# A change to a kernel

A Trainium2 kernel in raw Bass for eight cores. Each change is traced through the code before it is run; then its result is given, and at the end why.

## The inputs

From the reference program:

~~~python
kernel_name = 'mk_macaron_d1_jaxref_1024_391525'
def setup_inputs(seed: int = 0):
    np.random.seed(seed)
    _w = jnp.asarray
    def _L0_attn_setup():
        import jax, jax.numpy as jnp
        import numpy as np
        H = 16
        WIN = 256
        key = jax.random.key(seed)
        k1, k2, k3, k4 = jax.random.split(key, 4)
        B, N, C = (2, 4096, 1024)
        x = jax.random.normal(k1, (B, N, C), dtype=jnp.float32)
        w_qkv = jax.random.normal(k2, (C, 3 * C), dtype=jnp.float32) * 0.02
        w_proj = jax.random.normal(k3, (C, C), dtype=jnp.float32) * 0.02
        b_proj = jax.random.normal(k4, (C,), dtype=jnp.float32) * 0.02
        return {'x': x, 'w_qkv': w_qkv, 'w_proj': w_proj, 'b_proj': b_proj}
    _L0_attn_in = _L0_attn_setup()
    def _L0_ffn_setup():
        import jax, jax.numpy as jnp
        import numpy as np
        B, S, H, E = (4, 2048, 1024, 8)
        key = jax.random.key(seed)
        k1, k2, k3 = jax.random.split(key, 3)
        scale_w = 1.0 / np.sqrt(H)
        return {'x': jax.random.normal(k1, (B, S, H), dtype=jnp.float32), 'router_w': jax.random.normal(k2, (H, E), dtype=jnp.float32) * scale_w, 'router_b': jnp.zeros((E,), dtype=jnp.float32), 'expert_w': jax.random.normal(k3, (E, H, H), dtype=jnp.float32) * scale_w, 'expert_b': jnp.zeros((E, H), dtype=jnp.float32)}
    _L0_ffn_in = _L0_ffn_setup()
    _d = {
        "L0_attn_x": _L0_attn_in["x"],
        "L0_attn_w_qkv": _L0_attn_in["w_qkv"],
        "L0_attn_w_proj": _L0_attn_in["w_proj"],
        "L0_attn_b_proj": _L0_attn_in["b_proj"],
        "L0_ffn_router_w": _L0_ffn_in["router_w"],
        "L0_ffn_router_b": _L0_ffn_in["router_b"],
        "L0_ffn_expert_w": _L0_ffn_in["expert_w"],
        "L0_ffn_expert_b": _L0_ffn_in["expert_b"],
    }
    _x0 = _d["L0_attn_x"]
    _d["L0_attn_x"] = jax.random.normal(jax.random.fold_in(jax.random.key(seed), 1), (32, 2048, 1024), dtype=_x0.dtype)
    del _x0
    return _d
~~~

## The kernel

This version passes the check below. Parts that the changes do not touch are left out, as marked.

~~~python
import numpy as np
import concourse.bass as bass
import concourse.mybir as mybir
from concourse.bass_utils import run_bass_kernel_spmd
F32 = mybir.dt.float32
BF16 = mybir.dt.bfloat16
U32 = mybir.dt.uint32
I32 = mybir.dt.int32
AF = mybir.ActivationFunctionType
ALU = mybir.AluOpType
AX = mybir.AxisListType
B_TOT, S, DM = 32, 2048, 1024
H, DH = 16, 64
NCORE = 8
NSEQ = B_TOT // NCORE
NB = S // 128
NBLK = NSEQ * NB
KC = DM // 128
NE = 8
EPS = 1e-5
NT = NSEQ * S
BAT = 4
NBAT = NBLK // BAT
NPAGE = NBLK + NE - 1
FAR = 1.0e9
LAG = 3
TURN = 2
R_XA = 5
R_XNA = 12
U0, U1 = -20, 4 * NBLK + 27
def chunks_of(b):
    return [c for c in range(3) if 0 <= b % NB + c - 1 < NB]
# ... lines 33 to 41 left out
        for kind, at in (("t2", -18), ("t3", 11)):
# ... lines 43 to 53 left out
        for half, at in ((0, LAG + 4), (1, LAG + 5)):
# ... lines 55 to 57 left out
def by_dve(kind, which):
    return kind in ("proj", "lg", "rk", "t", "t2", "t3")
UNITS = fill_units()
PARTS = {p: i for i, p in enumerate(
    [(26, "P"), (27, "P"), (28, "P"), (28, "X"), (28, "Y"), (30, "P"), (31, "P"), (32, "P"), (32, "X"), (32, "Y"),
     (33, "P"), (33, "X"), (33, "Y"), (34, "P"), (35, "P"), (36, "P"), (36, "X")])}
UNIT_AT = {(kind, which): i for i, (_, _, kind, which) in enumerate(UNITS)}
BY_ACT = [0]
BY_DVE = [0]
# ... lines 67 to 69 left out
STEP_UNITS = {(u, at): [] for u in range(U0, U1) for at in range(2)}
for _i, _x in enumerate(UNITS):
    STEP_UNITS[_x[0], _x[1]].append(_i)
NUNIT = 3
def unit_bank(i):
    return 5 + i % NUNIT
class Queue:
    def __init__(self, eng):
        self.e = eng
        self.seen = {}
    def wait_ge(self, sem, n):
        if n > self.seen.get(sem.name, 0):
            self.e.wait_ge(sem, n)
            self.seen[sem.name] = n
    def landed(self, sems, i):
        if i >= 0:
            self.wait_ge(sems[i % len(sems)], 16 * (i // len(sems) + 1))
    def landed_upto(self, sems, n):
        for j in range(len(sems)):
            done = len(range(j, n, len(sems)))
            self.wait_ge(sems[j], 16 * done)
class K:
    pass
def unit_done(q, k, kind, which):
    q.wait_ge(k.s_u, UNIT_AT[kind, which] + 1)
def unit_out(q, k, i):
    _, _, kind, which = UNITS[i]
    if by_dve(kind, which):
        q.wait_ge(k.s_ud, BY_DVE[i] + 1)
    else:
        q.wait_ge(k.s_ua, BY_ACT[i] + 1)
def const_layout():
    at, out = 0, {}
    for name, n in (("desc", BAT * NE), ("tri", 72), ("p128", 1), ("evec", NE), ("eps", 1), ("none", NPAGE), ("tok", 2 * NBLK),
                    ("ln2", 1), ("zero", 1)):
        out[name] = (at, at + n)
        at += n
    return out, at
CONST, NCONST = const_layout()
def build_nc():
    nc = bass.Bass("TRN2", target_bir_lowering=False)
    k = K()
    k.x_d = nc.dram_tensor("x", [NT, DM], F32, kind="ExternalInput").ap()
    k.y_d = nc.dram_tensor("y", [NT + 512, DM], F32, kind="ExternalOutput").ap()
    k.wqkv_d = nc.dram_tensor("wqkv", [128, KC, 3 * DM], F32, kind="ExternalInput").ap()
    k.wproj_d = nc.dram_tensor("wproj", [128, KC, DM], F32, kind="ExternalInput").ap()
    k.bproj_d = nc.dram_tensor("bproj", [1, DM], F32, kind="ExternalInput").ap()
    k.rw_d = nc.dram_tensor("rw", [128, KC, NE], F32, kind="ExternalInput").ap()
    k.rb_d = nc.dram_tensor("rb", [1, NE], F32, kind="ExternalInput").ap()
    k.ew_d = nc.dram_tensor("ew", [16, 128, NE, 512], F32, kind="ExternalInput").ap()
    k.eb_d = nc.dram_tensor("eb", [2, NE * 512], F32, kind="ExternalInput").ap()
    k.cf_d = nc.dram_tensor("cf", [128, NCONST], F32, kind="ExternalInput").ap()
    k.cb_d = nc.dram_tensor("cb", [128, 640], BF16, kind="ExternalInput").ap()
    k.xs_d = nc.dram_tensor("xs", [NPAGE * 128, DM], BF16, kind="ExternalOutput").ap()
    k.ys_d = nc.dram_tensor("ys", [NPAGE * 128, DM], BF16, kind="ExternalOutput").ap()
    k.x2_d = nc.dram_tensor("x2", [NT + 512, DM], BF16, kind="ExternalOutput").ap()
    k.meta_d = nc.dram_tensor("meta", [NPAGE * 128, 2], F32, kind="ExternalOutput").ap()
    k.wkc_d = nc.dram_tensor("wkc", [16, 128, NE * 512], BF16, kind="ExternalOutput").ap()
    k.ebc_d = nc.dram_tensor("ebc", [2, 128, NE * 512], BF16, kind="ExternalOutput").ap()
    k.tab_d = nc.dram_tensor("tab", [2, 128], U32, kind="ExternalOutput").ap()
    held = []
    def sb(name, shape, dtype):
        t = nc.sbuf_tensor(name, shape, dtype)
        held.append(t)
        return t.__enter__()
    def drop(n):
        while len(held) > n:
            held.pop().__exit__(None, None, None)
    def sem(name):
        s = nc.semaphore(name)
        held.append(s)
        return s.__enter__()
    def sems(name, n):
        return [sem(f"{name}{i}") for i in range(n)]
    k.cf = sb("cf_sb", [128, NCONST], F32)
    k.cb = sb("cb_sb", [128, 640], BF16)
    k.rw = sb("rw_sb", [128, KC, NE], BF16)
    k.rb = sb("rb_sb", [128, NE], F32)
# ... lines 148 to 174 left out
    k.lim = sb("lim", [128, NE], F32)
    k.cur = sb("cur", [128, NE], F32)
    k.lc = sb("lc", [128, NE], F32)
    k.nxt = sb("nxt", [128, 1], F32)
    k.te = sb("te", [128, NE], F32)
    k.tf = sb("tf", [128, 1], F32)
    k.nmin = sb("nmin", [128, 4, 4], F32)
    k.sums = sb("sums", [128, 4, 4], F32)
    k.rec = sb("rec", [128, 4, 4], F32)
    k.meta = sb("meta_sb", [128, NBLK, 2], F32)
    k.mz = sb("meta_zero", [128, 2 * NPAGE], F32)
    shared = len(held)
    k.wk = [sb(f"wk{i}", [128, NE * 512], BF16) for i in range(16)]
    k.eb = [sb(f"eb{i}_sb", [128, NE * 512], BF16) for i in range(2)]
    experts = len(held)
    k.xa = sb("xa", [128, R_XA, DM], F32)
    k.xna = sb("xna", [128, R_XNA, DM], BF16)
    k.xnaT = sb("xnaT", [128, 2, KC, 128], BF16)
    drop(experts)
    k.xpg = sb("xpg", [128, 3, DM], BF16)
    k.xsT = sb("xsT", [128, 2, KC, 128], BF16)
    both = len(held)
    k.yst = sb("yst", [128, 3, DM], BF16)
    drop(both)
    k.x2g = sb("x2g", [128, 4, DM], BF16)
    k.z = sb("z", [128, 3, DM], F32)
    k.yo = sb("yo", [128, 3, DM], F32)
    k.mt = sb("mt", [128, NPAGE, 2], F32)
    k.me = sb("me", [128, NPAGE], F32)
    k.ix = sb("ix", [128, NPAGE], U32)
    drop(shared)
    k.wqk = sb("wqk", [128, KC, 2 * DM], BF16)
    k.wv = sb("wv", [128, KC, DM], BF16)
    k.xnT = sb("xnT", [128, 2, KC, 256], BF16)
    k.wp = sb("wp", [128, KC, DM], BF16)
    k.kT = sb("kT", [128, KC, 6 * 128], BF16)
    k.qT = sb("qT", [128, KC, 6 * 128], BF16)
    k.v = sb("vtok", [128, 8, DM], BF16)
    k.p = sb("p", [128, 4, 4 * 384], BF16)
    k.pT = sb("pT", [128, 4, 12, 128], BF16)
    k.aT = sb("aT", [128, 2, KC, 128], BF16)
    k.xn2 = sb("xn2", [128, 2, DM], BF16)
    k.x1 = sb("x1", [128, 8, DM], BF16)
    k.ysg = sb("ysg", [128, 2, DM], BF16)
    k.xb = sb("xb", [128, 2, DM], F32)
    k.xn3 = sb("xn3", [128, 8, DM], BF16)
    k.xn3T = sb("xn3T", [128, 2, KC, 128], BF16)
    drop(shared)
    ps = nc.psum_tensor("PS", [128, 4096], F32)
    held.append(ps)
    k.ps = ps.__enter__()
    drop(len(held) - 1)
    pt = nc.psum_tensor("PT", [128, 8192], BF16)
    held.append(pt)
    k.pt = pt.__enter__()
    k.s_c = sems("const", 5)
    k.s_eb = sems("expert_bias", 2)
    k.s_wk = sems("expert_w", 16)
    k.s_wb = sems("attn_w", 4)
    k.s_xa = sems("xa_in", R_XA)
    k.s_tp = sem("xa_turned")
    k.s_xe = sem("xa_T")
    k.s_sc = [sems("scatterA", R_XNA), sems("scatterC", 8)]
    k.s_xpg = sems("page_in", 3)
    k.s_pgT = sem("page_turned")
    k.s_pge = sem("page_evicted")
    k.s_ys = sems("ys_out", 3)
    k.s_tab = sems("tab", 4)
    k.s_g = sems("ysg_in", 2)
    k.s_xb = sems("xb_in", 2)
    k.s_x2o = sems("x2_out", 4)
    k.s_mz = sem("meta_zero")
    k.s_mzo = sem("meta_cleared")
    k.s_ms = sems("meta_out", 8)
    k.s_mt = sems("meta_in", 3)
    k.s_wc = sems("expert_copy", 18)
    k.s_x2g = sems("x2_gathered", 4)
    k.s_ix = sem("page_tokens")
    k.s_z = sem("x2_with_bias")
    k.s_y = sems("y_out", 3)
    k.s_mv = sems("ln_stats", 3)
    k.s_inv = sems("ln_inv", 3)
    k.s_xn = sems("ln_done", 3)
    k.s_lg = sem("logits")
    k.s_ls = sem("logits_shifted")
    k.s_ex = sem("router_exp")
# ... lines 261 to 266 left out
    k.s_bias = sem("bias_added")
    k.s_x1 = sem("x1")
    k.s_xbp = sem("x1_bproj")
    k.s_u = sem("unit")
# ... lines 271 to 276 left out
    k.s_pn = sem("p_normed")
    k.s_pv = sem("pv")
    k.s_at = sem("aT")
    with nc.Block() as block:
        block.tensor(lambda e: tensor_program(Queue(e), k))
# ... lines 282 to 284 left out
        block.sync(lambda e: sync_program(Queue(e), k))
    drop(0)
    return nc
def bank(k, i, off=0, width=512):
    return k.ps[:, 512 * i + off:512 * i + off + width]
def cf(k, name, p=128):
    a, b = CONST[name]
    return k.cf[0:p, a:b]
def logit_cols(m):
    return 512 * (m % 2)
def rank_cols(m):
    return 512 * (2 + m % 2)
GROUPS = [(0, 8), (8, 40), (40, NPAGE)]
class ExpertOffsets:
    def __init__(self, eng):
        self.e = eng
        self.reg = eng.alloc_register("expert")
    def load(self, entry):
        self.e.reg_load(self.reg, entry)
        return self.e.snap(self.reg, min_val=0, max_val=(NE - 1) * 512)
    def give_back(self, v, aps):
        for ap in aps:
            self.e.free_register(bass.RegisterHandle(self.e.lower_ap(ap).regref, self.e.engine))
        self.e.free_register(self.e.lower_val(v * 2))
        self.e.free_register(v.val)
def tensor_program(q, k):
    t = q.e
    def logits(b, src, at):
        for kk in range(KC):
            i = t.matmul(k.ps[:, at:at + NE], src[:, kk, :], k.rw[:, kk, :], start=(kk == 0), stop=(kk == KC - 1))
        return i
    def ranks(m, at):
        q.wait_ge(k.s_oh, m + 1)
        oh = k.oh[:, m % 2, :, :]
        tri, ones = k.cb[:, 0:128], k.cb[:, 128:256]
        for j in range(BAT + 1):
            out = k.ps[:, at + NE * j:at + NE * (j + 1)]
            if j < BAT:
                i = t.matmul(out, tri, oh[:, j, :], start=True, stop=(j == 0))
            for a in range(j):
                i = t.matmul(out, ones, oh[:, a, :], start=(a == 0 and j == BAT), stop=(a == j - 1))
        return i
    def turn_page(n):
        q.landed(k.s_xpg, n)
        q.wait_ge(k.s_pge, n - 1)
        for kk in range(KC):
            at = 1024 * (6 + n % 2) + 128 * kk
            m = t.transpose(k.pt[:, at:at + 128], k.xpg[:, n % 3, 128 * kk:128 * kk + 128], k.cb[:, 256:384])
        m.then_inc(k.s_pgT, 1)
    offsets = ExpertOffsets(t)
    def experts(c):
        q.landed(k.s_tab[2 * c + 1:2 * c + 2], 0)
        v = offsets.load(k.tabrow[0:1, c, 0:1])
        turn_page(c * NPAGE)
        for i in range(NPAGE):
            n = c * NPAGE + i
            if i + 1 < NPAGE:
                turn_page(n + 1)
            if i == 0:
                for j in range(16):
                    q.wait_ge(k.s_wk[j], 16 * (c + 1))
            q.wait_ge(k.s_pge, n + 1)
            q.wait_ge(k.s_bias, 2 * (n - 3) + 2)
            aps = [k.wk[j][:, bass.ds(v, 512)] for j in range(16)]
            ahead = None
            for kk in range(KC):
                for half in range(2):
                    m = t.matmul(bank(k, 2 * (n % 3) + half), k.xsT[:, n % 2, kk, :], aps[2 * kk + half],
                                 start=(kk == 0), stop=(kk == KC - 1))
                if kk == 3 and i + 1 < NPAGE:
                    ahead = offsets.load(k.tabrow[0:1, c, i + 1:i + 2])
            m.then_inc(k.s_xl, 1)
            offsets.give_back(v, aps)
            v = ahead
    def scores(u, pair):
        b, qd = u // 4, u % 4
        f = 2 * qd + pair
        ch = chunks_of(b)
        first = b + ch[0] - 1
        runs = []
        for j in range(len(ch)):
            at = (first + j) % 6
            if runs and runs[-1][0] + runs[-1][1] == at:
# ... lines 368 to 375 left out
        for at, n, j in runs:
            for sub in range(2):
                rows = slice(64 * sub, 64 * sub + 64)
                t.matmul(bank(k, 2 * pair + sub, 128 * j, 128 * n), k.qT[rows, f, 128 * (b % 6):128 * (b % 6) + 128],
                         k.kT[rows, f, 128 * at:128 * (at + n)], start=True, stop=False, skip_group_check=True)
        side = [j for j, c in enumerate(ch) if c != 1]
        w = 256 if len(side) == 2 else 128
        a = 384 if ch[0] == 0 else 512
        for sub in range(2):
            at = 512 * (2 * pair + sub) + 128 * side[0]
            out = bass.AP(k.ps, at, [[4096, 128], [256, w // 128], [1, 128]])
            m = t.matmul(out, k.cb[:, 256:384], k.cb[:, a:a + w], start=False, stop=True, skip_group_check=True)
        m.then_inc(k.s_s, 1)
    def unit(i):
        _, _, kind, which = UNITS[i]
        out = unit_bank(i)
        ident = k.cb[:, 256:384]
        if i >= NUNIT:
            unit_out(q, k, i - NUNIT)
        if kind == "t":
            old, pair = which
            n = 2 * len(chunks_of(old // 4))
            q.wait_ge(k.s_pn, old + 1)
            for j in range(n):
                at = 128 * (pair * n + j)
                m = t.transpose(k.pt[:, 1024 * out + 128 * j:1024 * out + 128 * j + 128], k.p[:, old % 4, at:at + 128], ident)
        elif kind == "t2":
            b = which[0]
            q.wait_ge(k.s_xn[1], b + 1)
            for j in range(KC):
                m = t.transpose(k.pt[:, 1024 * out + 128 * j:1024 * out + 128 * j + 128], k.xn2[:, b % 2, 128 * j:128 * j + 128], ident)
        elif kind == "t3":
            b = which[0]
            q.wait_ge(k.s_xn[2], b + 1)
            for j in range(KC):
                m = t.transpose(k.pt[:, 1024 * out + 128 * j:1024 * out + 128 * j + 128], k.xn3[:, b % 8, 128 * j:128 * j + 128], ident)
# ... lines 412 to 441 left out
    def pv(u):
# ... lines 443 to 447 left out
        for pair in range(2):
            for j, c in enumerate(ch):
                for sub in range(2):
                    h = 4 * qd + 2 * pair + sub
                    at = 512 * 4 + 256 * (u % 2) + 128 * pair
                    m = t.matmul(k.ps[64 * sub:64 * sub + 64, at:at + 128], k.v[:, (b + c - 1) % 8, 64 * h:64 * h + 64],
                                 k.pT[:, u % 4, (2 * pair + sub) * len(ch) + j, :],
                                 start=(j == 0), stop=(j == len(ch) - 1))
        m.then_inc(k.s_pv, 1)
    for i in range(5):
        q.landed(k.s_c[i:i + 1], 0)
    def turn_xa(b):
        q.wait_ge(k.s_xn[0], b + 1)
        q.wait_ge(k.s_xe, b - 1)
        for kk in range(KC):
            at = 1024 * (4 + b % 2) + 128 * kk
            m = t.transpose(k.pt[:, at:at + 128], k.xna[:, b % R_XNA, 128 * kk:128 * kk + 128], k.cb[:, 256:384])
        m.then_inc(k.s_tp, 1)
    for b in range(NBLK + 5):
# ... lines 467 to 472 left out
        if 1 <= b <= NBLK:
            q.wait_ge(k.s_xe, b)
            m, j = (b - 1) // BAT, (b - 1) % BAT
            if j == 0:
                q.wait_ge(k.s_rr, m - 1)
            logits(b - 1, k.xnaT[:, (b - 1) % 2, :, :], logit_cols(m) + NE * j).then_inc(k.s_lg, 1)
    experts(0)
    for u in range(U0, U1):
# ... lines 481 to 493 left out
def vector_program(q, k):
    v = q.e
    turn = [0]
    def stats(which, n, src, u=None):
        j = turn[0] = 1 - turn[0]
        v.bn_stats(k.mv6[:, j, 0:6], src[:, 0:512])
        v.bn_stats(k.mv6[:, j, 6:12], src[:, 512:1024])
        if u is not None:
            route_part(u, "Y")
        v.drain()
        q.wait_ge(k.s_inv[which] if which else k.s_xn[0], n - 1)
        v.bn_aggr(k.mva[:, which, n % 2, :], k.mv6[:, j, :]).then_inc(k.s_mv[which], 1)
    def norm(which, n, out, src):
        q.wait_ge(k.s_inv[which], n + 1)
        v.tensor_scalar(out, src, k.mva[:, which, n % 2, 0:1], k.inv[:, which, n % 2, :],
                        op0=ALU.subtract, op1=ALU.mult).then_inc(k.s_xn[which], 1)
    def route_reset():
        for x in (k.cnt, k.lim, k.cur, k.lc, k.nxt, k.te):
            v.memset(x[:, :], 0.0)
        v.drain()
    def bat(ap, n=BAT):
        p, f = ap.ap[0], ap.ap[-1]
        return bass.AP(ap.tensor, ap.offset, [list(p), [0, n], list(f)])
    def per(ap, n=NE):
        p, f = ap.ap[0], ap.ap[-1]
        return bass.AP(ap.tensor, ap.offset, [list(p), list(f), [0, n]])
    def choose(m, part):
        lg, oh = k.lg[:, m % 2, :, :], k.oh[:, m % 2, :, :]
        desc = cf(k, "desc")
        if part == 0:
            q.wait_ge(k.s_lg, BAT * (m + 1))
            q.wait_ge(k.s_ex, m - 1)
            at = logit_cols(m)
# ... lines 527 to 539 left out
    def place(m, part):
# ... lines 541 to 561 left out
        elif part == 6:
            v.tensor_tensor(k.dif[:, :], k.nb[:, 0:NE], k.lc[:, :], op=ALU.subtract)
            v.tensor_tensor(k.e8[:, 0, :], k.nb[:, 0:NE], k.ni[:, :], op=ALU.add)
            v.tensor_scalar(k.e8[:, 1, :], k.nb[:, 0:NE], cf(k, "p128"), None, op0=ALU.is_le)
            v.tensor_copy(k.nxt[:, :], k.nb[:, NE:NE + 1])
        elif part == 7:
# ... lines 568 to 587 left out
    def take_ranks(at):
        return v.tensor_tensor(k.rk[:, :, :], k.ps[:, at:at + (BAT + 1) * NE], bat(k.cnt[:, :], BAT + 1), op=ALU.add)
    def route1(m):
        for part in range(6):
            choose(m, part)
            if part < 5:
                v.drain()
    def route2(m):
        for part in range(13):
            place(m, part)
            if part < 12:
                v.drain()
    def route_part(u, where):
        for (r, at), part in PARTS.items():
            if at == where and (u - r) % 16 == 0 and 0 <= (u - r) // 16 < NBAT:
                m = NBAT + (u - r) // 16
                if part < 5:
                    choose(m, part + 1)
                else:
                    place(m, part - 4)
                return True
        return False
    def table(c):
        v.tensor_tensor(k.te[:, :], k.te[:, :], cf(k, "evec"), op=ALU.mult)
        v.drain()
        v.tensor_reduce(k.tf[:, :], k.te[:, :], axis=AX.X, op=ALU.add)
        v.drain()
        v.tensor_copy(k.tabcol[:, c:c + 1], k.tf[:, :]).then_inc(k.s_te, 1)
    offsets = ExpertOffsets(v)
    def bias(i):
        n = i
        at = offsets.load(k.tabrow[0:1, 0, i:i + 1])
        aps = [k.eb[half][:, bass.ds(at, 512)] for half in range(2)]
        q.wait_ge(k.s_xl, n + 1)
        q.landed(k.s_ys, n - 3)
        for half in range(2):
            v.tensor_tensor(k.yst[:, n % 3, 512 * half:512 * half + 512], bank(k, 2 * (n % 3) + half), aps[half],
                            op=ALU.add).then_inc(k.s_bias, 1)
        offsets.give_back(at, aps)
    def tokens(g):
        a, b = GROUPS[g]
        q.landed(k.s_mt[g:g + 1], 0)
        v.scalar_tensor_tensor(k.me[:, a:b], k.mt[:, a:b, 0], 0.5, cf(k, "none")[:, a:b], op0=ALU.is_le, op1=ALU.mult)
        v.drain()
        v.scalar_tensor_tensor(k.ix[:, a:b], k.mt[:, a:b, 0], -1.0, k.me[:, a:b], op0=ALU.add,
                               op1=ALU.add).then_inc(k.s_ix, 1)
    def gated_bias(i):
        at = offsets.load(k.tabrow[0:1, 1, i:i + 1])
        aps = [k.eb[half][:, bass.ds(at, 512)] for half in range(2)]
        q.landed(k.s_x2g, i)
        q.wait_ge(k.s_bias, 2 * (NPAGE + i - 3) + 2)
        for half in range(2):
            h = slice(512 * half, 512 * half + 512)
            m = v.scalar_tensor_tensor(k.z[:, i % 3, h], aps[half], k.mt[:, i, 1:2], k.x2g[:, i % 4, h],
                                       op0=ALU.mult, op1=ALU.add)
        m.then_inc(k.s_z, 1)
        offsets.give_back(at, aps)
    def finish(i):
        n = NPAGE + i
        q.wait_ge(k.s_xl, n + 1)
        q.wait_ge(k.s_z, i + 1)
        q.landed(k.s_y, i - 3)
        for half in range(2):
            h = slice(512 * half, 512 * half + 512)
            v.scalar_tensor_tensor(k.yo[:, i % 3, h], bank(k, 2 * (n % 3) + half), k.mt[:, i, 1:2], k.z[:, i % 3, h],
                                   op0=ALU.mult, op1=ALU.add).then_inc(k.s_bias, 1)
    def row_min(u, pair):
        w = 128 * len(chunks_of(u // 4))
        q.wait_ge(k.s_s, 2 * u + pair + 1)
        v.tensor_reduce(k.nmin[:, u % 4, 2 * pair:2 * pair + 2],
                        bass.AP(k.ps, 1024 * pair, [[4096, 128], [512, 2], [1, w]]),
                        axis=AX.X, op=ALU.min).then_inc(k.s_m, 1)
    def recip(u):
        q.wait_ge(k.s_e, 4 * u + 4)
        q.wait_ge(k.s_pn, u - 3)
        v.reciprocal(k.rec[:, u % 4, :], k.sums[:, u % 4, :]).then_inc(k.s_rc, 1)
        if route_part(u + 1, "P"):
            v.drain()
    def first_residual(b, u):
        q.landed(k.s_g, b)
        q.landed(k.s_xb, b)
        q.landed(k.s_x2o, b - 8)
        v.scalar_tensor_tensor(k.x1[:, b % 8, :], k.ysg[:, b % 2, :], k.gate[:, 0, b:b + 1], k.xb[:, b % 2, :],
                               op0=ALU.mult, op1=ALU.add).then_inc(k.s_x1, 1)
        route_part(u, "X")
        v.drain()
        stats(1, b, k.x1[:, b % 8, :], u)
    def evict(i):
        _, _, kind, which = UNITS[i]
        src = bank(k, unit_bank(i))
        q.wait_ge(k.s_u, i + 1)
        if kind == "t":
            old, pair = which
            n = 2 * len(chunks_of(old // 4))
            q.wait_ge(k.s_pv, old - 3)
            at = 1024 * unit_bank(i)
            m = v.tensor_copy(k.pT[:, old % 4, pair * n:pair * n + n, :], k.pt[:, at:at + 128 * n])
        elif kind == "t2":
            b = which[0]
            if b >= 4:
                unit_done(q, k, "qk", (b // 2 - 2, 7))
            at = 1024 * unit_bank(i)
            m = v.tensor_copy(k.xnT[:, b // 2 % 2, :, 128 * (b % 2):128 * (b % 2) + 128], k.pt[:, at:at + 1024])
        elif kind == "t3":
            b = which[0]
            if b >= 2:
# ... lines 694 to 710 left out
    def evict_all(u, at, last):
        for i in STEP_UNITS[u, at]:
            kind, which = UNITS[i][2:]
            if by_dve(kind, which) and (kind == "proj") == last:
                evict(i)
    def alone(u):
        for where in ("X", "Y"):
            route_part(u, where)
            v.drain()
# ... lines 720 to 775 left out
    table(1)
    q.wait_ge(k.s_eb[0], 32)
    q.wait_ge(k.s_eb[1], 32)
    q.landed(k.s_tab[3:4], 0)
    tokens(0)
# ... lines 781 to 788 left out
def scalar_program(q, k):
    a = q.e
    def ln_inv(which, n):
        j = n % 2
        q.wait_ge(k.s_mv[which], n + 1)
        a.activation(k.lnv[:, which, j, :], k.mva[:, which, j, 1:2], AF.Ln, bias=cf(k, "eps"), scale=1.0)
        a.drain()
        q.wait_ge(k.s_xn[which], n - 1)
        a.activation(k.inv[:, which, j, :], k.lnv[:, which, j, :], AF.Exp, bias=cf(k, "zero"),
                     scale=-0.5).then_inc(k.s_inv[which], 1)
    def norm0(b):
        j = b % 2
        a.activation(k.nmi[:, j, 0:1], k.mva[:, 0, j, 0:1], AF.Copy, bias=0.0, scale=-1.0)
        a.drain()
        a.activation(k.nmi[:, j, 1:2], k.nmi[:, j, 0:1], AF.Copy, bias=0.0, scale=k.inv[:, 0, j, :])
        a.drain()
        q.landed(k.s_sc[0], b - R_XNA)
        a.activation(k.xna[:, b % R_XNA, :], k.xa[:, b % R_XA, :], AF.Identity, bias=k.nmi[:, j, 1:2],
                     scale=k.inv[:, 0, j, :]).then_inc(k.s_xn[0], 1)
    def router_exp(m):
        q.wait_ge(k.s_ls, m + 1)
        q.wait_ge(k.s_rt, m - 1)
        a.activation(k.ex[:, m % 2, :, :], k.lg[:, m % 2, :, :], AF.Exp, bias=cf(k, "ln2"), scale=1.0).then_inc(k.s_ex, 1)
    def store_ys(i):
        n = i
        q.wait_ge(k.s_bias, 2 * n + 2)
        a.dma_start(k.ys_d[128 * i:128 * i + 128, :], k.yst[:, n % 3, :]).then_inc(k.s_ys[n % 3], 16)
    def exp(u, h):
        w = 128 * len(chunks_of(u // 4))
        q.wait_ge(k.s_m, 2 * u + h // 2 + 1)
        if u >= 4:
            unit_done(q, k, "t", (u - 4, 1))
        a.activation(k.p[:, u % 4, w * h:w * (h + 1)], bank(k, h, 0, w), AF.Exp, bias=k.nmin[:, u % 4, h:h + 1],
                     scale=-1.0, accum_out=k.sums[:, u % 4, h:h + 1]).then_inc(k.s_e, 1)
    def evict(i):
        _, _, kind, which = UNITS[i]
        src = bank(k, unit_bank(i))
        q.wait_ge(k.s_u, i + 1)
        if kind == "v":
            b, half = which
            q.wait_ge(k.s_pv, 4 * (b - 6))
            m = a.copy(k.v[:, b % 8, 512 * half:512 * half + 512], src)
        else:
            g, j = which
            f = 2 * (j // 2)
            at = 256 * (g % 3)
            if j % 2 == 0:
                m = a.activation(k.qT[:, f:f + 2, at:at + 256], src, AF.Copy, bias=0.0, scale=-0.125)
            else:
                m = a.copy(k.kT[:, f:f + 2, at:at + 256], src)
        m.then_inc(k.s_ua, 1)
    def evict_all(u, at):
        for i in STEP_UNITS[u, at]:
            if not by_dve(*UNITS[i][2:]):
                evict(i)
    def evict_page(n):
        q.wait_ge(k.s_pgT, n + 1)
        q.wait_ge(k.s_xl, n - 1)
        at = 1024 * (6 + n % 2)
        a.copy(k.xsT[:, n % 2, :, :], k.pt[:, at:at + 1024]).then_inc(k.s_pge, 1)
    def evict_pv(u):
        b, half = u // 4, u % 4 // 2
        q.wait_ge(k.s_pv, u + 1)
        if b >= 2:
            q.wait_ge(k.s_u, UNIT_AT[("proj", (b - 2, 1))] + 1)
        a.copy(k.aT[:, b % 2, 4 * half:4 * half + 4, :], bank(k, 4)).then_inc(k.s_at, 1)
    for i in range(5):
        q.landed(k.s_c[i:i + 1], 0)
    def evict_xa(b):
        q.wait_ge(k.s_tp, b + 1)
        q.wait_ge(k.s_lg, b - 1)
        at = 1024 * (4 + b % 2)
        a.copy(k.xnaT[:, b % 2, :, :], k.pt[:, at:at + 1024]).then_inc(k.s_xe, 1)
    for b in range(NBLK + 5):
        if b < NBLK:
# ... lines 864 to 884 left out
        if (u - 9) % 4 == 0 and 0 <= (u - 9) // 4 < NBLK:
            ln_inv(2, (u - 9) // 4)
        evict_all(u, 1)
        if (u - LAG) % 2 == 1 and 0 <= u - LAG < 4 * NBLK:
            evict_pv(u - LAG)
        if (u - 28) % 16 == 0 and 0 <= (u - 28) // 16 < NBAT:
            router_exp(NBAT + (u - 28) // 16)
    for i in range(NPAGE):
        evict_page(NPAGE + i)
def gpsimd_program(q, k):
    p = q.e
    def expert_weights(j):
        p.dma_start(k.wk[j][:, :], k.ew_d[j]).then_inc(k.s_wk[j], 16)
    def expert_biases():
        for j in range(2):
            p.dma_start(k.eb[j][:, :], k.eb_d[j:j + 1, :].partition_broadcast(128)).then_inc(k.s_eb[j], 16)
    def weights_again(js):
        for j in js:
            p.dma_start(k.wk[j][:, :], k.wkc_d[j]).then_inc(k.s_wk[j], 16)
    def scatter(c, b, src):
        p.indirect_dma_start(k.xs_d, bass.IndirectOffsetOnAxis(k.slot[:, c, b:b + 1], 0), src,
                             None).then_inc(k.s_sc[c][b % len(k.s_sc[c])], 16)
    def gather_ys(b):
        p.indirect_dma_start(k.ysg[:, b % 2, :], None, k.ys_d,
                             bass.IndirectOffsetOnAxis(k.slot[:, 0, b:b + 1], 0)).then_inc(k.s_g[b % 2], 16)
    def scatter_meta(b):
        p.indirect_dma_start(k.meta_d, bass.IndirectOffsetOnAxis(k.slot[:, 1, b:b + 1], 0), k.meta[:, b, :],
                             None).then_inc(k.s_ms[b % 8], 16)
    def gather_x2(i):
        q.wait_ge(k.s_ix, 1 + sum(a <= i for a, _ in GROUPS[1:]))
        q.wait_ge(k.s_z, i - 3)
        p.indirect_dma_start(k.x2g[:, i % 4, :], None, k.x2_d,
                             bass.IndirectOffsetOnAxis(k.ix[:, i:i + 1], 0)).then_inc(k.s_x2g[i % 4], 16)
    def scatter_y(i):
        q.wait_ge(k.s_bias, 2 * (NPAGE + i) + 2)
        p.indirect_dma_start(k.y_d, bass.IndirectOffsetOnAxis(k.ix[:, i:i + 1], 0), k.yo[:, i % 3, :],
                             None).then_inc(k.s_y[i % 3], 16)
    def norm_p(u):
        w = 128 * len(chunks_of(u // 4))
        q.wait_ge(k.s_rc, u + 1)
        for h in range(4):
            x = k.p[:, u % 4, w * h:w * (h + 1)]
            m = p.tensor_scalar(x, x, k.rec[:, u % 4, h:h + 1], 1.0, op0=ALU.mult, op1=ALU.mult)
        m.then_inc(k.s_pn, 1)
    def add_bproj(b):
        q.wait_ge(k.s_xn[1], b + 1)
        x = k.x1[:, b % 8, :]
        p.tensor_tensor(x, x, k.bproj[:, :], op=ALU.add).then_inc(k.s_xbp, 1)
    p.dma_start(k.rw[:, :, :], k.rw_d).then_inc(k.s_c[2], 16)
    p.dma_start(k.bproj[:, :], k.bproj_d[0:1, :].partition_broadcast(128)).then_inc(k.s_c[3], 16)
    expert_weights(0)
    for m in range(NBAT):
        if m + 1 < 16:
            expert_weights(m + 1)
        if m == 0:
            expert_biases()
        q.wait_ge(k.s_rt, m + 1)
        for b in range(BAT * m, BAT * (m + 1)):
            scatter(0, b, k.xna[:, b % R_XNA, :])
    q.wait_ge(k.s_xl, NPAGE)
    for j in range(18):
        q.landed(k.s_wc[j:j + 1], 0)
    p.dma_start(k.wqk[:, :, 0:DM], k.wqkv_d[:, :, 0:DM]).then_inc(k.s_wb[0], 16)
    p.dma_start(k.wqk[:, :, DM:2 * DM], k.wqkv_d[:, :, DM:2 * DM]).then_inc(k.s_wb[1], 16)
    q.landed_upto(k.s_ys, NPAGE)
    for u in range(U0 - 8, U1):
        if 0 <= u - 1 < 4 * NBLK:
            norm_p(u - 1)
        if (u + 28) % 4 == 0 and 0 <= (u + 28) // 4 < NBLK:
            b = (u + 28) // 4
            q.wait_ge(k.s_x1, b - 1)
            gather_ys(b)
            if b == 1:
                p.dma_start(k.wv[:, :, :], k.wqkv_d[:, :, 2 * DM:3 * DM]).then_inc(k.s_wb[2], 16)
            if b == 2:
                p.dma_start(k.wp[:, :, :], k.wproj_d).then_inc(k.s_wb[3], 16)
        if (u + 18) % 4 == 0 and 0 <= (u + 18) // 4 < NBLK:
            add_bproj((u + 18) // 4)
        if u == 4 * NBLK - 12:
            unit_done(q, k, "qk", (NBLK // 2 - 1, 7))
            weights_again(range(0, 7))
        if u == 4 * NBLK + 1:
            q.wait_ge(k.s_s, 8 * NBLK)
            weights_again((9, 10, 11))
        if u == 4 * NBLK + 4:
            q.wait_ge(k.s_pv, 4 * NBLK)
            weights_again((12, 13, 14, 15))
            p.dma_start(k.eb[0][:, :], k.ebc_d[0]).then_inc(k.s_eb[0], 16)
        if u == 4 * NBLK + 6:
            unit_done(q, k, "proj", (NBLK - 1, 1))
            weights_again((7, 8))
            p.dma_start(k.eb[1][:, :], k.ebc_d[1]).then_inc(k.s_eb[1], 16)
        for i in range(BAT):
            if (u - 38 - i) % 16 == 0 and 0 <= (u - 38 - i) // 16 < NBAT:
                m = (u - 38 - i) // 16
                b = BAT * m + i
                q.wait_ge(k.s_rt, NBAT + m + 1)
                scatter(1, b, k.xn3[:, b % 8, :])
                q.wait_ge(k.s_mzo, 16)
                q.landed(k.s_ms, b - 8)
                scatter_meta(b)
    q.wait_ge(k.s_u, len(UNITS))
    q.landed_upto(k.s_sc[1], NBLK)
    q.landed_upto(k.s_x2o, NBLK)
    for i in range(NPAGE + 3):
        if i < NPAGE:
# ... lines 991 to 993 left out
def sync_program(q, k):
    y = q.e
    def load_xa(b):
        q.wait_ge(k.s_xn[0], b - R_XA + 1)
        y.dma_start(k.xa[:, b % R_XA, :], k.x_d[128 * b:128 * b + 128, :]).then_inc(k.s_xa[b % R_XA], 16)
    def table(c):
        q.wait_ge(k.s_te, c + 1)
        y.dma_start(k.tab_d[c, :], k.tabcol[:, c:c + 1]).then_inc(k.s_tab[2 * c], 16)
        q.landed(k.s_tab[2 * c:2 * c + 1], 0)
        y.dma_start(k.tabrow[0:1, c, :], k.tab_d[c:c + 1, :]).then_inc(k.s_tab[2 * c + 1], 16)
    def page(c, i):
        n = c * NPAGE + i
        q.wait_ge(k.s_pgT, n - 2)
        y.dma_start(k.xpg[:, n % 3, :], k.xs_d[128 * i:128 * i + 128, :]).then_inc(k.s_xpg[n % 3], 16)
    def load_xb(b):
        q.wait_ge(k.s_x1, b - 1)
        y.dma_start(k.xb[:, b % 2, :], k.x_d[128 * b:128 * b + 128, :]).then_inc(k.s_xb[b % 2], 16)
    def store_x2(b):
        unit_out(q, k, UNIT_AT["proj", (b, 1)])
        y.dma_start(k.x2_d[128 * b:128 * b + 128, :], k.x1[:, b % 8, :]).then_inc(k.s_x2o[b % 4], 16)
    y.dma_start(k.cf[:, :], k.cf_d).then_inc(k.s_c[0], 16)
    y.dma_start(k.cb[:, :], k.cb_d).then_inc(k.s_c[1], 16)
    y.dma_start(k.rb[:, :], k.rb_d[0:1, :].partition_broadcast(128)).then_inc(k.s_c[4], 16)
    q.wait_ge(k.s_mz, 1)
    y.dma_start(k.meta_d.rearrange("(p a) c -> p (a c)", p=128), k.mz[:, :]).then_inc(k.s_mzo, 16)
    for b in range(NBLK):
        load_xa(b)
    table(0)
    q.landed_upto(k.s_sc[0], NBLK)
    for i in range(NPAGE):
        page(0, i)
        if i < 16:
            q.wait_ge(k.s_wk[i], 16)
            y.dma_start(k.wkc_d[i], k.wk[i][:, :]).then_inc(k.s_wc[i], 16)
        elif i < 18:
            q.wait_ge(k.s_eb[i - 16], 16)
            y.dma_start(k.ebc_d[i - 16], k.eb[i - 16][:, :]).then_inc(k.s_wc[i], 16)
    q.wait_ge(k.s_xl, NPAGE)
    q.landed_upto(k.s_ys, NPAGE)
    for j in range(18):
        q.landed(k.s_wc[j:j + 1], 0)
    for u in range(U0 - 8, U1):
        if (u + 28) % 4 == 0 and 0 <= (u + 28) // 4 < NBLK:
            load_xb((u + 28) // 4)
        if (u - 10) % 4 == 0 and 0 <= (u - 10) // 4 < NBLK:
            store_x2((u - 10) // 4)
    table(1)
    q.landed_upto(k.s_sc[1], NBLK)
    q.landed_upto(k.s_x2o, NBLK)
    q.wait_ge(k.s_u, len(UNITS))
    q.landed_upto(k.s_ms, NBLK)
    for g, (a, b) in enumerate(GROUPS):
        y.dma_start(k.mt[:, a:b, :],
                    k.meta_d[128 * a:128 * b, :].rearrange("(n p) c -> p n c", p=128)).then_inc(k.s_mt[g], 16)
    for i in range(NPAGE):
        page(1, i)
    q.landed_upto(k.s_y, NPAGE)
def _pm_kf(w):
    f = w.shape[1]
    return np.ascontiguousarray(w.reshape(KC, 128, f).transpose(1, 0, 2))
def _pm_ew(w):
    return np.ascontiguousarray(
        w.reshape(NE, KC, 128, 2, 512).transpose(1, 3, 2, 0, 4).reshape(16, 128, NE, 512))
def _consts():
# ... lines 1058 to 1060 left out
    def put(name, x):
        a, b = CONST[name]
        cfa[:, a:b] = x
    put("desc", np.tile(np.arange(NE, 0, -1), BAT)[None, :])
    tri = np.ones((NE + 1, NE))
    tri[:NE] = np.arange(NE)[:, None] > np.arange(NE)[None, :]
    put("tri", tri.reshape(1, -1))
    put("p128", 128.0 * r[:, None])
    put("evec", 512.0 * np.arange(NE)[None, :])
    put("eps", EPS)
    put("none", NT + 1 + r[:, None] + 128 * (np.arange(NPAGE)[None, :] % 4))
    tok = np.zeros((128, NBLK, 2))
    tok[:, :, 0] = r[:, None] + 128 * np.arange(NBLK)[None, :] + 1
    put("tok", tok.reshape(128, -1))
    put("ln2", np.log(2.0))
    cba = np.ones((128, 640), np.float32)
    cba[:, 0:128] = r[:, None] < r[None, :]
    cba[:, 256:384] = np.eye(128)
    cba[:, 384:512] = np.where(r[:, None] <= r[None, :], 0.0, FAR)
    cba[:, 512:640] = np.where(r[:, None] >= r[None, :], 0.0, FAR)
    return cfa, cba.astype(ml_dtypes.bfloat16)
def kernel(L0_attn_x, L0_attn_w_qkv, L0_attn_w_proj, L0_attn_b_proj,
           L0_ffn_router_w, L0_ffn_router_b, L0_ffn_expert_w, L0_ffn_expert_b):
    x = np.asarray(L0_attn_x, dtype=np.float32)
    cfa, cba = _consts()
    eb = np.asarray(L0_ffn_expert_b, dtype=np.float32).reshape(NE, 2, 512)
    w = {
        "wqkv": _pm_kf(np.asarray(L0_attn_w_qkv, dtype=np.float32)),
# ... lines 1089 to 1103 left out
~~~

## The check

Each version is built for the chip and then run in the instruction-level simulator with its race detector on. The run must end, and the outputs must be finite and agree with the reference within bounds. A version can fail by a data race, a semaphore race, a deadlock, NaN or inf, wrong values, a read of memory that it has not written, or a refusal by the build. The simulator fills memory that was never written with NaN and refuses most reads of bytes that still belong to an earlier tile.

## Change 1, to the kernel above

~~~diff
--- before.py
+++ after.py
@@ -184,41 +184,52 @@
     k.meta = sb("meta_sb", [128, NBLK, 2], F32)
     k.mz = sb("meta_zero", [128, 2 * NPAGE], F32)
     shared = len(held)
-    k.wk = [sb(f"wk{i}", [128, NE * 512], BF16) for i in range(16)]
-    k.eb = [sb(f"eb{i}_sb", [128, NE * 512], BF16) for i in range(2)]
+    k.wk = [[sb(f"wk{i}", [128, NE * 512], BF16) for i in range(16)], [None] * 16]
+    k.eb = [[sb(f"eb{i}_sb", [128, NE * 512], BF16) for i in range(2)], [None] * 2]
     experts = len(held)
     k.xa = sb("xa", [128, R_XA, DM], F32)
     k.xna = sb("xna", [128, R_XNA, DM], BF16)
     k.xnaT = sb("xnaT", [128, 2, KC, 128], BF16)
     drop(experts)
-    k.xpg = sb("xpg", [128, 3, DM], BF16)
-    k.xsT = sb("xsT", [128, 2, KC, 128], BF16)
-    both = len(held)
+    k.xpg = [sb("xpg", [128, 3, DM], BF16), None]
+    k.xsT = [sb("xsT", [128, 2, KC, 128], BF16), None]
     k.yst = sb("yst", [128, 3, DM], BF16)
-    drop(both)
+    drop(shared)
+    k.ysg = sb("ysg", [128, 2, DM], BF16)
+    k.xb = sb("xb", [128, 2, DM], F32)
+    k.xn2 = sb("xn2", [128, 2, DM], BF16)
+    k.xnT = sb("xnT", [128, 2, KC, 256], BF16)
+    k.wv = sb("wv", [128, KC, DM], BF16)
+    k.v = sb("vtok", [128, 8, DM], BF16)
+    k.x1 = sb("x1", [128, 8, DM], BF16)
+    k.xn3 = sb("xn3", [128, 8, DM], BF16)
+    k.kT = sb("kT", [128, KC, 6 * 128], BF16)
+    k.qT = sb("qT", [128, KC, 6 * 128], BF16)
+    k.p = sb("p", [128, 4, 4 * 384], BF16)
+    k.pT = sb("pT", [128, 4, 12, 128], BF16)
+    k.wp = sb("wp", [128, KC, DM], BF16)
+    k.aT = sb("aT", [128, 2, KC, 128], BF16)
+    k.xn3T = sb("xn3T", [128, 2, KC, 128], BF16)
+    k.wqk = sb("wqk", [128, KC, 2 * DM], BF16)
+    drop(shared)
+    for i in range(9):
+        k.wk[1][i] = sb(f"wl{i}", [128, NE * 512], BF16)
+    k.z = sb("z", [128, 3, DM], F32)
+    sb("unused", [128, 2, DM], BF16)
+    for i in range(9, 12):
+        k.wk[1][i] = sb(f"wl{i}", [128, NE * 512], BF16)
+    for i in range(2):
+        k.eb[1][i] = sb(f"el{i}_sb", [128, NE * 512], BF16)
     k.x2g = sb("x2g", [128, 4, DM], BF16)
-    k.z = sb("z", [128, 3, DM], F32)
     k.yo = sb("yo", [128, 3, DM], F32)
+    k.xsT[1] = sb("xlT", [128, 2, KC, 128], BF16)
+    k.xpg[1] = sb("xlg", [128, 3, DM], BF16)
     k.mt = sb("mt", [128, NPAGE, 2], F32)
     k.me = sb("me", [128, NPAGE], F32)
     k.ix = sb("ix", [128, NPAGE], U32)
-    drop(shared)
-    k.wqk = sb("wqk", [128, KC, 2 * DM], BF16)
-    k.wv = sb("wv", [128, KC, DM], BF16)
-    k.xnT = sb("xnT", [128, 2, KC, 256], BF16)
-    k.wp = sb("wp", [128, KC, DM], BF16)
-    k.kT = sb("kT", [128, KC, 6 * 128], BF16)
-    k.qT = sb("qT", [128, KC, 6 * 128], BF16)
-    k.v = sb("vtok", [128, 8, DM], BF16)
-    k.p = sb("p", [128, 4, 4 * 384], BF16)
-    k.pT = sb("pT", [128, 4, 12, 128], BF16)
-    k.aT = sb("aT", [128, 2, KC, 128], BF16)
-    k.xn2 = sb("xn2", [128, 2, DM], BF16)
-    k.x1 = sb("x1", [128, 8, DM], BF16)
-    k.ysg = sb("ysg", [128, 2, DM], BF16)
-    k.xb = sb("xb", [128, 2, DM], F32)
-    k.xn3 = sb("xn3", [128, 8, DM], BF16)
-    k.xn3T = sb("xn3T", [128, 2, KC, 128], BF16)
+    sb("unused2", [128, 2048 - 16 * NPAGE], mybir.dt.uint8)
+    for i in range(12, 16):
+        k.wk[1][i] = sb(f"wl{i}", [128, NE * 512], BF16)
     drop(shared)
     ps = nc.psum_tensor("PS", [128, 4096], F32)
     held.append(ps)
@@ -325,11 +336,12 @@
                 i = t.matmul(out, ones, oh[:, a, :], start=(a == 0 and j == BAT), stop=(a == j - 1))
         return i
     def turn_page(n):
+        c = n // NPAGE
         q.landed(k.s_xpg, n)
         q.wait_ge(k.s_pge, n - 1)
         for kk in range(KC):
             at = 1024 * (6 + n % 2) + 128 * kk
-            m = t.transpose(k.pt[:, at:at + 128], k.xpg[:, n % 3, 128 * kk:128 * kk + 128], k.cb[:, 256:384])
+            m = t.transpose(k.pt[:, at:at + 128], k.xpg[c][:, n % 3, 128 * kk:128 * kk + 128], k.cb[:, 256:384])
         m.then_inc(k.s_pgT, 1)
     offsets = ExpertOffsets(t)
     def experts(c):
@@ -345,11 +357,11 @@
                     q.wait_ge(k.s_wk[j], 16 * (c + 1))
             q.wait_ge(k.s_pge, n + 1)
             q.wait_ge(k.s_bias, 2 * (n - 3) + 2)
-            aps = [k.wk[j][:, bass.ds(v, 512)] for j in range(16)]
+            aps = [k.wk[c][j][:, bass.ds(v, 512)] for j in range(16)]
             ahead = None
             for kk in range(KC):
                 for half in range(2):
-                    m = t.matmul(bank(k, 2 * (n % 3) + half), k.xsT[:, n % 2, kk, :], aps[2 * kk + half],
+                    m = t.matmul(bank(k, 2 * (n % 3) + half), k.xsT[c][:, n % 2, kk, :], aps[2 * kk + half],
                                  start=(kk == 0), stop=(kk == KC - 1))
                 if kk == 3 and i + 1 < NPAGE:
                     ahead = offsets.load(k.tabrow[0:1, c, i + 1:i + 2])
@@ -617,7 +629,7 @@
     def bias(i):
         n = i
         at = offsets.load(k.tabrow[0:1, 0, i:i + 1])
-        aps = [k.eb[half][:, bass.ds(at, 512)] for half in range(2)]
+        aps = [k.eb[0][half][:, bass.ds(at, 512)] for half in range(2)]
         q.wait_ge(k.s_xl, n + 1)
         q.landed(k.s_ys, n - 3)
         for half in range(2):
@@ -633,7 +645,7 @@
                                op1=ALU.add).then_inc(k.s_ix, 1)
     def gated_bias(i):
         at = offsets.load(k.tabrow[0:1, 1, i:i + 1])
-        aps = [k.eb[half][:, bass.ds(at, 512)] for half in range(2)]
+        aps = [k.eb[1][half][:, bass.ds(at, 512)] for half in range(2)]
         q.landed(k.s_x2g, i)
         q.wait_ge(k.s_bias, 2 * (NPAGE + i - 3) + 2)
         for half in range(2):
@@ -845,7 +857,7 @@
         q.wait_ge(k.s_pgT, n + 1)
         q.wait_ge(k.s_xl, n - 1)
         at = 1024 * (6 + n % 2)
-        a.copy(k.xsT[:, n % 2, :, :], k.pt[:, at:at + 1024]).then_inc(k.s_pge, 1)
+        a.copy(k.xsT[n // NPAGE][:, n % 2, :, :], k.pt[:, at:at + 1024]).then_inc(k.s_pge, 1)
     def evict_pv(u):
         b, half = u // 4, u % 4 // 2
         q.wait_ge(k.s_pv, u + 1)
@@ -894,13 +906,13 @@
 def gpsimd_program(q, k):
     p = q.e
     def expert_weights(j):
-        p.dma_start(k.wk[j][:, :], k.ew_d[j]).then_inc(k.s_wk[j], 16)
+        p.dma_start(k.wk[0][j][:, :], k.ew_d[j]).then_inc(k.s_wk[j], 16)
     def expert_biases():
         for j in range(2):
-            p.dma_start(k.eb[j][:, :], k.eb_d[j:j + 1, :].partition_broadcast(128)).then_inc(k.s_eb[j], 16)
+            p.dma_start(k.eb[0][j][:, :], k.eb_d[j:j + 1, :].partition_broadcast(128)).then_inc(k.s_eb[j], 16)
     def weights_again(js):
         for j in js:
-            p.dma_start(k.wk[j][:, :], k.wkc_d[j]).then_inc(k.s_wk[j], 16)
+            p.dma_start(k.wk[1][j][:, :], k.wkc_d[j]).then_inc(k.s_wk[j], 16)
     def scatter(c, b, src):
         p.indirect_dma_start(k.xs_d, bass.IndirectOffsetOnAxis(k.slot[:, c, b:b + 1], 0), src,
                              None).then_inc(k.s_sc[c][b % len(k.s_sc[c])], 16)
@@ -941,11 +953,14 @@
         q.wait_ge(k.s_rt, m + 1)
         for b in range(BAT * m, BAT * (m + 1)):
             scatter(0, b, k.xna[:, b % R_XNA, :])
+    q.landed_upto(k.s_sc[0], NBLK)
+    q.wait_ge(k.s_lg, NBLK)
+    q.wait_ge(k.s_xn[0], NBLK)
+    p.dma_start(k.wqk[:, :, 0:DM], k.wqkv_d[:, :, 0:DM]).then_inc(k.s_wb[0], 16)
+    p.dma_start(k.wqk[:, :, DM:2 * DM], k.wqkv_d[:, :, DM:2 * DM]).then_inc(k.s_wb[1], 16)
     q.wait_ge(k.s_xl, NPAGE)
     for j in range(18):
         q.landed(k.s_wc[j:j + 1], 0)
-    p.dma_start(k.wqk[:, :, 0:DM], k.wqkv_d[:, :, 0:DM]).then_inc(k.s_wb[0], 16)
-    p.dma_start(k.wqk[:, :, DM:2 * DM], k.wqkv_d[:, :, DM:2 * DM]).then_inc(k.s_wb[1], 16)
     q.landed_upto(k.s_ys, NPAGE)
     for u in range(U0 - 8, U1):
         if 0 <= u - 1 < 4 * NBLK:
@@ -962,18 +977,27 @@
             add_bproj((u + 18) // 4)
         if u == 4 * NBLK - 12:
             unit_done(q, k, "qk", (NBLK // 2 - 1, 7))
-            weights_again(range(0, 7))
+            weights_again((0, 1, 2, 3, 4, 12, 13, 14, 15))
+        if u == 4 * NBLK - 8:
+            q.wait_ge(k.s_pv, 4 * NBLK - 12)
+            weights_again((5,))
+        if u == 4 * NBLK - 6:
+            unit_done(q, k, "t3", (NBLK - 5, 0))
+            q.landed_upto(k.s_x2o, NBLK - 4)
+            q.wait_ge(k.s_xn[2], NBLK - 4)
+            weights_again((7,))
         if u == 4 * NBLK + 1:
             q.wait_ge(k.s_s, 8 * NBLK)
             weights_again((9, 10, 11))
         if u == 4 * NBLK + 4:
             q.wait_ge(k.s_pv, 4 * NBLK)
-            weights_again((12, 13, 14, 15))
-            p.dma_start(k.eb[0][:, :], k.ebc_d[0]).then_inc(k.s_eb[0], 16)
-        if u == 4 * NBLK + 6:
-            unit_done(q, k, "proj", (NBLK - 1, 1))
-            weights_again((7, 8))
-            p.dma_start(k.eb[1][:, :], k.ebc_d[1]).then_inc(k.s_eb[1], 16)
+            weights_again((6,))
+            for j in range(2):
+                p.dma_start(k.eb[1][j][:, :], k.ebc_d[j]).then_inc(k.s_eb[j], 16)
+        if u == 4 * NBLK + 9:
+            q.landed_upto(k.s_x2o, NBLK)
+            q.wait_ge(k.s_xn[2], NBLK)
+            weights_again((8,))
         for i in range(BAT):
             if (u - 38 - i) % 16 == 0 and 0 <= (u - 38 - i) // 16 < NBAT:
                 m = (u - 38 - i) // 16
@@ -1004,7 +1028,7 @@
     def page(c, i):
         n = c * NPAGE + i
         q.wait_ge(k.s_pgT, n - 2)
-        y.dma_start(k.xpg[:, n % 3, :], k.xs_d[128 * i:128 * i + 128, :]).then_inc(k.s_xpg[n % 3], 16)
+        y.dma_start(k.xpg[c][:, n % 3, :], k.xs_d[128 * i:128 * i + 128, :]).then_inc(k.s_xpg[n % 3], 16)
     def load_xb(b):
         q.wait_ge(k.s_x1, b - 1)
         y.dma_start(k.xb[:, b % 2, :], k.x_d[128 * b:128 * b + 128, :]).then_inc(k.s_xb[b % 2], 16)
@@ -1024,10 +1048,10 @@
         page(0, i)
         if i < 16:
             q.wait_ge(k.s_wk[i], 16)
-            y.dma_start(k.wkc_d[i], k.wk[i][:, :]).then_inc(k.s_wc[i], 16)
+            y.dma_start(k.wkc_d[i], k.wk[0][i][:, :]).then_inc(k.s_wc[i], 16)
         elif i < 18:
             q.wait_ge(k.s_eb[i - 16], 16)
-            y.dma_start(k.ebc_d[i - 16], k.eb[i - 16][:, :]).then_inc(k.s_wc[i], 16)
+            y.dma_start(k.ebc_d[i - 16], k.eb[0][i - 16][:, :]).then_inc(k.s_wc[i], 16)
     q.wait_ge(k.s_xl, NPAGE)
     q.landed_upto(k.s_ys, NPAGE)
     for j in range(18):
~~~

### Trace

**1. Hunks in order.**
- Allocation: `k.wk`, `k.eb`, `k.xpg` and `k.xsT` become pairs; the attention buffers are reordered; the last phase gets its own `wl0..15`, `el0..1`, `xlg`, `xlT` and two fillers.
- `turn_page`, `experts`, `bias`, `gated_bias`, `evict_page`, `page`, `expert_weights`, `expert_biases`, `weights_again` and the `wkc`/`ebc` copies pick index 0 or 1.
- The gpsimd `wqk` loads move before `q.wait_ge(k.s_xl, NPAGE)`, behind waits on `s_sc[0]`, `s_lg` and `s_xn[0]`.
- The reloads are regrouped at u = 244, 248, 250, 257, 260 and 265, with new waits on `s_pv`, `t3`, `s_x2o` and `s_xn[2]`.

**2. Offsets (bytes per partition above `shared`, NBLK = 64, NPAGE = 71).**
- Phase A: wk 0–131072, eb –147456, xa –167936, xna –192512, xnaT –196608. After the drop: xpg 147456–153600, xsT –157696, yst –163840.
- Attention: ysg 0, xb 4096, xn2 12288, xnT 16384, wv 24576, v 40960, x1 57344, xn3 73728, kT 90112, qT 102400, p 114688, pT 126976, wp 139264, aT 155648, xn3T 159744, wqk 163840–196608.
- Last: wl0–8 0–73728, z –86016, filler –90112, wl9–11 –114688, el –131072, x2g –139264, yo –151552, xlT –155648, xlg –161792, mt+me+ix 1136 plus filler 912 to 163840, wl12–15 –196608.

The old attention list also sums to 196608, so the peak does not grow. If the allocator rounds the small tensors, the shift is tens of bytes. Space closes.

**3. Early `wqk`.** Does it overwrite something live during `experts(0)`? It covers xa slot 4 (163840–167936), xna and xnaT, and starts exactly where yst ends. xa is read by the statistics and by `norm0`; `s_xn[0] >= 64` comes after the last `norm0`, whose `inv` depends on `s_mv[0]`. xna is read by the turns and by the scatters: `landed_upto(k.s_sc[0], NBLK)` waits for totals, and `s_lg >= 64` follows all turns and all reads of xnaT. Nothing in those three waits depends on later gpsimd work. Closed.

**4. Attention buffers over phase A.** ysg and xb lie on wk0 and wk1. `gather_ys` and `load_xb` both come after `s_xl >= 71`, the 18 `s_wc` sems and `landed_upto(k.s_ys, NPAGE)`. wp covers eb, xpg and part of xsT; its DMA is issued inside the gpsimd loop, after the same waits. aT and xn3T cover xsT and yst; their writers descend from `gather_ys` through `s_g`, `first_residual` and `s_xn[1]`. Every other buffer but `wqk` (step 3) and `wv`, whose DMA is issued after the same waits, hangs on that chain as well, so no write comes early.

**5. u = 244.** The reloads are 0–4 and 12–15, over ysg, xb, xn2, xnT, wv and wqk. `unit_done "qk" (31,7)` needs xnT of blocks 62 and 63, hence t2 of 63, hence `s_xn[1] = 64`, which is after `first_residual(63)`. So ysg, xb and xn2 are dead. xnT, wv and wqk were already overwritten at this same wait in the version that passed, which settles the order of the v units in the unseen `fill_units`.

**6. u = 248.** wl5 covers v slots 0–3, last holding blocks 56–59. Block 60 (u = 240..243) is the last reader of block 59; block 61 reads 60..62. `s_pv >= 244` is exactly pv 0..243. `norm_p(247)` has already run, so the PE has what pv 243 needs, and `scatter(1, 52)` went out at u = 246. No cycle.

**7. u = 250, memory.** wl7 covers x1 slots 0–3, blocks 56–59. The readers are `norm(2, 59)` (`s_xn[2] >= 60`) and the stores 56..59. `UNIT_AT` must hold `("t3", (59, 0))`; the line that forms this key is left out, so nothing rests on it. Provided the store wait really means that stores 0..59 have landed, the bytes are free.

**8. u = 250, the store semaphores.** `q.landed_upto(k.s_x2o, NBLK - 4)` runs over four sems. For each j, `len(range(j, 60, 4))` is 15, so the wait is `s_x2o[j] >= 240`. `store_x2` increments `k.s_x2o[b % 4]` by 16: on sem 0, stores 0, 4, ..., 56 make 240, and store 60 takes it to 256. Can store 60 be in flight while this wait is pending?

`store_x2(60)` waits only `unit_out(q, k, UNIT_AT["proj", (60, 1)])`. That projection needs pv of block 60, hence `norm_p(243)`, issued at gpsimd u = 244. Nothing in the printed chain makes it follow gpsimd's u = 250. Store 61 on sem 1 is behind `norm_p(250)`, issued at u = 251, after the wait: its projection, a unit of u = 252, is queued behind the `t` unit of 250. Stores 62 and 63 need `norm_p(251)` or later, which gpsimd issues after the wait.

**9. Is store 56 known to have landed before store 60 starts?** The only mid-stream wait on these sems is `q.landed(k.s_x2o, b - 8)` in `first_residual`; its last trip, b = 63, waits for store 55. For earlier blocks that wait protects the sem: `first_residual(b)` observes store b-8 before the vector queue evicts projection b-4, so store b-4 cannot be in flight with it. For store 60 the observer would be `first_residual(64)`, which does not exist. The sync loop has no wait on `s_x2o` until after its end.

Sharing a queue does not help. The Trainium skill's DMA page states that completion is not FIFO per issuing engine, and that when two in-flight DMAs share one semaphore, the earlier one's threshold can be reached with the later one's engine increments. So 240 on sem 0 can be made of part of store 56 and part of store 60. The old code never met this: after store 55 its waits were for the full 256.

The kernel elsewhere spends a wait solely on this hazard: `q.landed(k.s_ms, b - 8)` precedes `scatter_meta(b)` although each block reads its own columns of `k.meta`. In ordinary timing store 56 is issued 16 steps earlier and would long have landed, so values would hardly change; the ordering is still missing.

**10. Remaining reloads.** u = 257: `s_s >= 512` frees kT and qT for wl9–11. u = 260: `s_pv >= 256` frees v slots 4–7, p and the start of pT. u = 265 waits for the full 256 on each `s_x2o` sem and for `s_xn[2] >= 64`; scatter 55, which norm 63 needs, was issued at u = 249. Each of the 16 `s_wk` gets exactly one second load, reaching the 32 that `experts(1)` awaits.

**11. Last phase.** mt, xlg and xlT are written behind sync's `s_u` total; x2g, z and yo behind gpsimd's `s_u` and `s_sc[1]` totals or what follows from them. `n // NPAGE` gives 0 for n < 71 and 1 from there, matching `page(c, i)`. Closed.

**12. Weighing.** Layout, early load and indexing hold up. The one fault found is the partial wait at u = 250, `s_x2o >= 240`, which on sem 0 increments of store 60 can meet in place of those of 56. The expected result is a semaphore race report. The doubt is whether the detector treats stores of one queue, so far apart, as ordered.

Verdict before the run: it fails with a semaphore race (chance of passing: 27 in 100).

### Result

The version failed with a semaphore race.

~~~text
SemaphoreRace: Pool (I-45512) waits for semaphore $170 x2_out0 >= 240, which can be met by SP (I-46620) (incremented it to 240) and also by SP (I-46628) (incremented it to 256): on hardware the wait may pass after either.
~~~

## Trying a fix

Steps 8 and 9 found this: $170 is `s_x2o[0]`, Pool's 240 is `landed_upto(k.s_x2o, NBLK - 4)`, and SP's 240 and 256 are stores 56 and 60. The repair must order each store after its predecessor's landing; `store_x2` does so for all four semaphores.

~~~diff
--- before.py
+++ after.py
@@ -1035,4 +1035,5 @@
     def store_x2(b):
         unit_out(q, k, UNIT_AT["proj", (b, 1)])
+        q.landed(k.s_x2o, b - 4)
         y.dma_start(k.x2_d[128 * b:128 * b + 128, :], k.x1[:, b % 8, :]).then_inc(k.s_x2o[b % 4], 16)
     y.dma_start(k.cf[:, :], k.cf_d).then_inc(k.s_c[0], 16)
~~~

Before store 60, SP waits for `s_x2o[0] >= 240`, so the step to 256 follows every increment that Pool counted; stores 61 to 63 are covered likewise. No cycle arises, because store b-4 was issued earlier by the same queue. The memory layout is unchanged. The remaining risk is an overlap in the late reloads or the last phase that this report hid, but the offsets and totals recounted there close. Chance of passing: 88 in 100.

The patched version passed the check.

The run confirms that `q.landed(k.s_x2o, b - 4)` removes the race, and the check found no second fault; the patched version was not run on a chip. It cures the fault. "The repair must order each store after its predecessor's landing" is too strong: dropping the partial wait and moving reload 7 behind the full-count wait at u = 265 would also remove this race (not run), and the predecessor meant is b-4. Stores b-4 and b can no longer overlap.

## Why change 1 failed

The deciding rule is that an increment which a wait does not count is safe when it is ordered after the wait, or after the increments that the wait counted; store 60 was ordered after neither. The Trainium skill's DMA page gives the reason: two in-flight DMAs that share a semaphore can fill each other's count. Before the change, the closing waits asked for each semaphore's final total, which no later store could raise.

By that page the wait on sem 0 could pass on a chip while store 56 still reads `x1` (not run; unlikely in ordinary timing).

The trace in hindsight. The verdict before the run was right, and steps 8 and 9 decided it. One remark in step 4 is too wide: `wp` (139264–155648) covers only the second eb buffer, and `pT` covers the first; its conclusion stands. Step 9's account of why earlier blocks are safe rests on the vector queue's order, which is left out; steps 5, 7 and 10 also lean on unseen unit or `norm` lines. Step 9 is also wrong to say that the kernel spends the `s_ms` wait solely on this hazard: apart from that wait itself, the only printed wait on `s_ms` is `landed_upto(k.s_ms, NBLK)`, which asks for the final totals, so the printed code shows no other partial count there to protect. The result settles the doubt in step 12: the detector does not treat the two stores on SP as ordered. The patched version's pass supports the layout, the early `wqk` load and the `("t3", (59, 0))` key, all of which it keeps.

To carry over. Where a wait asks for a partial count on a semaphore that several DMAs share, check each DMA that the wait does not count: it must be ordered after the wait, or after the landing of the DMAs that the wait counts. DMAs issued from one queue need not complete in order.
